# A change to a kernel

A Trainium2 kernel in Tile for eight cores. Each change is traced through the code before it is run; then its result is given, and at the end why.

## The inputs

From the reference program:

~~~python
kernel_name = 'mk_vit_tower_d1_tok_img1024_r4_eba820'
~~~

The reference program's inputs, by name, type and shape, before any split over the cores:

~~~text
x: bfloat16 [16, 3, 96, 96]
L0_tok_W: bfloat16 [256, 768]
L0_tok_b: bfloat16 [256]
L0_attn_proj_w: bfloat16 [2, 256, 1024]
L0_attn_proj_b: bfloat16 [2, 1024]
L0_attn_reto_w: bfloat16 [2, 256, 256]
L0_attn_reto_b: bfloat16 [2, 256]
L0_attn_ln1_g: bfloat16 [2, 256]
L0_attn_ln1_b: bfloat16 [2, 256]
L0_attn_ln2_g: bfloat16 [2, 256]
L0_attn_ln2_b: bfloat16 [2, 256]
L0_attn_ffn1_w: bfloat16 [2, 256, 1024]
L0_attn_ffn1_b: bfloat16 [2, 1024]
L0_attn_ffn2_w: bfloat16 [2, 1024, 256]
L0_attn_ffn2_b: bfloat16 [2, 256]
L0_attn_lnf_g: bfloat16 [256]
L0_attn_lnf_b: bfloat16 [256]
L0_ffn_clip_x: bfloat16 [1]
L0_ffn_clip_down: bfloat16 [1]
L0_ffn_w_gate: bfloat16 [704, 256]
L0_ffn_w_up: bfloat16 [704, 256]
L0_ffn_w_down: bfloat16 [256, 704]
~~~

## The kernel

This version passes the check below. Lines that stand in the diff are not repeated here, as marked.

~~~python
import base64
import ml_dtypes
import numpy as np
from concourse import mybir
F32, BF16, F16 = mybir.dt.float32, mybir.dt.bfloat16, mybir.dt.float16
ALU, AF, AX = mybir.AluOpType, mybir.ActivationFunctionType, mybir.AxisListType
_POS = (
    r"q-s|`Kv4=mJ1S~Fj_A%l($jc9F0ybw$KZcIVA%XTYJz${3-MCEPQPM5RIBa2IY2T$0KYfCso=;yUU_T3mvE`P`|*FjUIY5RZf9S="
    r"Za87TIcW2~2G@MQ)ny<)Z|NMr6-G)wOc+)^npb*1vIuZLKm4&idQdSxWu`d4_(Ti8WX)E;`te!6I7|jVfd4T+v;8+e7mk}g9OiSs"
    r"{wZL;?MC-L<WGJ-=*sH7aSnaI<JKBJ&+|q<Fd8AhfKF0A^@@5wN8N0{!aBk}u8erUIX`v2-2Z>SwoC^*jAov`%5ZZ(UnyKa@Sy^~"
    r">W0g{mgj0e6vKMIZxv2HE};Rx?!a6>_kS=yzim0c2!MP)&Auo;OO0Q>Ql5Xm7h7^ai|eGmxsPeTi=NTGZKQv{;dEHNB<TOXy1HGz"
    r"rSV`tfNk`?XJRftXKOn@Rb?qZwD3Pa)l8|p0rG#pPknbgi2r}Tis?*0Kyw+t9kWkA;inb9f8}MrIzHh(VXjj@6Zj857eIKwY7BZl"
    r"p%s5WSq!Z`ZS@2{!oylWG1m+}Dv^CZ?^$8L5A5<jq8|Z2%?w??oAO=17bgEcco%m+8svq(Fp+OR(R;K$q1;bDGHw+={UTC6J&k%l"
    r"0HqqeM$vyi>sJ%L16F;%aoQq1F3f+w8{T|B+p-@%eR-U|bii}Jhtwax%=t$@rO!V<!ip)sF>*V<8(S_v{$P7Q*{?x9;755s<q>JV"
    r"C%9HWv}FrFmJVP)HLCZ%aOd*AE?Z$g`OxCNY=UJ!54%mhNUeXr<_BRvgd6m}(%ZYfKqYQJDe-+jl#~HJOX<YEW>0KC_y2!Cv9W|Y"
    r"Rc#VI9M*roPqya1UWsHsM^90|MP(De(r|CTPA9d#j015$e4DI3F^oUI^VTUpVCDk9wE$ed3HEV6^*E=#7OQzb>s4Yt*oJ;T)Mneg"
    r"(vST<<7QqzL=kvDsqcKg)d3ejAh=Gywv%-~<eQMbek(pdgJCPbhC{Tw0{?%%Su(S}{myScniPLOFKw;8_bBeYT|<7q5(@*r-0E9D"
    r"tk;#kmdbQLh)Pqxbczta90^Om!t5JAX<vIjuqt>zO=Lhn{^2M;h52B=gHZIoZe(P?a!BVsJa^*0l9**b6fCbk0F7`zNI&Pi;^luo"
    r"WL<2(5~jqyv^S5vk6(X33R2fT-$H1=v-Ll}t6wR<o9lc(U0WVL<O51Sojx5uLVD4@-Ir;<1U-+w8pn0Nd2unnu!cClQK3{nQjiWm"
    r"HR~upHe5hIM>ILVL%cA*>MF^;g=uTQNRxKIWu=Ke0?qM05T{{3{A+c;w5X9jsQ+xeG?IV6?X7k{?d6C*"
)
def input_shard_spec():
    every = ("core_a", "core_b", "hbm")
    return {
        "x": (every, None, None, None),
        "L0_attn_ffn2_w": (None, every, None),
        "L0_ffn_w_gate": (every, None),
        "L0_ffn_w_up": (every, None),
        "L0_ffn_w_down": (every, None),
    }
def kernel(tc, ins, outs):
    nc = tc.nc
    L, T = 36, 72
    EPS = 1e-5
    pe, dve, act, pool, sp = nc.tensor, nc.vector, nc.scalar, nc.gpsimd, nc.sync
    out = outs[0]
    groups = [list(range(8))]
    ET = mybir.EngineType
    def mm(o, lhsT, rhs, start=False, stop=False):
        pe.matmul(o, lhsT=lhsT, rhs=rhs, start=start, stop=stop, skip_group_check=True)
    def bc(ap, shape, axis):
        return ap.unsqueeze(axis).broadcast_to(shape)
    pos = np.frombuffer(base64.b85decode("".join(_POS)), dtype=np.float32)
    pos_hi = pos.astype(ml_dtypes.bfloat16)
    pos_lo = (pos - pos_hi.astype(np.float32)).astype(ml_dtypes.bfloat16)
    par = ((np.arange(128) % 32) < 16).astype(ml_dtypes.bfloat16)
    one = np.ones(128, ml_dtypes.bfloat16)
    pos_rows = np.concatenate([pos_hi.reshape(2, 128), pos_lo.reshape(2, 128), par[None], (one - par)[None]], 0)
    n = np.arange(L)
    diff = n[None, :] - n[:, None]
    table = np.zeros((128, 576), np.float16)
    for img in range(2):
        for j in range(4):
            for c in range(2):
                for pr in range(2):
                    h = 2 * (c * 4 + j) + pr
                    gam = 1.0 - 2.0 ** (-5.0 - h)
                    d = np.where(diff >= 0, gam ** diff.astype(np.float64), 0.0)
                    o = j * 144 + c * 72 + pr * 36
                    table[img * 64 : img * 64 + L, o : o + L] = d
    table_d = nc.inline_tensor(table, name="decay")
    pos_d = nc.inline_tensor(pos_rows, name="pos_rows")
    with tc.sbuf_pool(name="sb", bufs=1) as sb, tc.psum_pool(name="ps", bufs=1) as ps:
# ... lines 64 to 70 stand in the diff
        def ct(ap):
            return ap.rearrange("p (c t) -> p c t", c=2)
        X = ct(X_[:, 0:144])
        def kmaj(ap):
            return ap.rearrange("(c p) n -> p c n", p=128)
        def rows(name):
            t = ins[name]
            if len(t.shape) == 2:
                return t[:, :].rearrange("l (c p) -> (l c) p", p=128)
            return t[:].rearrange("(c p) -> c p", p=128)
        xt = sb.tile([36, 16, 96], BF16, name="xt")
        w_tok = sb.tile([128, 2, 768], BF16, name="w_tok")
        v1 = sb.tile([32, 128], BF16, name="v1")
        v2 = sb.tile([36, 128], BF16, name="v2")
        tab = sb.tile([128, 576], F16, name="tab")
        w_proj = [sb.tile([128, 2, 1024], BF16, name=f"w_proj{l}") for l in range(2)]
        w_reto = [sb.tile([128, 2, 256], BF16, name=f"w_reto{l}") for l in range(2)]
        w_ffn1 = [sb.tile([128, 2, 1024], BF16, name=f"w_ffn1{l}") for l in range(2)]
        w_ffn2 = sb.tile([128, 2, 256], BF16, name="w_ffn2")
        pvrow = sb.tile([1, 2, 256], BF16, name="pvrow")
        wgu = sb.tile([88, 2, 256], BF16, name="wgu")
        wd = sb.tile([32, 704], BF16, name="wd")
# ... lines 93 to 108 stand in the diff
        sp.dma_start(out=wgu[:, 0, :], in_=ins["L0_ffn_w_gate"][:, :])
        sp.dma_start(out=wgu[:, 1, :], in_=ins["L0_ffn_w_up"][:, :])
        sp.dma_start(out=wd[:], in_=ins["L0_ffn_w_down"][:, :])
        sp.dma_start(out=w_reto[1][:], in_=kmaj(ins["L0_attn_reto_w"][1]))
        sp.dma_start(out=w_proj[1][:], in_=kmaj(ins["L0_attn_proj_w"][1]))
        sp.dma_start(out=w_ffn1[1][:], in_=kmaj(ins["L0_attn_ffn1_w"][1]))
        sp.dma_start(out=clips[:, 0:1], in_=ins["L0_ffn_clip_x"][:].partition_broadcast(128))
        sp.dma_start(out=clips[:, 1:2], in_=ins["L0_ffn_clip_down"][:].partition_broadcast(128))
        warm = sb.tile([128, 512], BF16, name="warm")
        dve.memset(warm[:], 0.0)
        o = 0
        for name, cnt in (
            (None, 6),
            ("L0_tok_b", 2),
            ("L0_attn_ln1_g", 4),
            ("L0_attn_ln1_b", 4),
            ("L0_attn_proj_b", 16),
        ):
            act.dma_start(out=v1[o : o + cnt], in_=pos_d[:, :] if name is None else rows(name))
            o += cnt
        P_HI, P_LO, PAR, TOKB, LN1G, LN1B, PROJB = 0, 2, 4, 6, 8, 12, 16
        o = 0
        for name, cnt in (
            ("L0_attn_ln2_g", 4),
            ("L0_attn_ln2_b", 4),
            ("L0_attn_reto_b", 4),
            ("L0_attn_ffn1_b", 16),
            ("L0_attn_ffn2_b", 4),
# ... lines 137 to 143 stand in the diff
        MS.__enter__()
        epst = sb.tile([128, 2], F32, name="epst")
        dve.memset(epst[:, 0:1], EPS)
        dve.memset(epst[:, 1:2], EPS * EPS)
        EPS_AP, EPS2_AP = epst[:, 0:1], epst[:, 1:2]
        def load_rsqrt():
            act.preload_act_table(AF.Abs_reciprocal_sqrt)
        def load_gelu():
            act.preload_act_table(AF.Gelu)
        def load_silu():
            act.preload_act_table(AF.Silu)
        load_rsqrt()
        oneh = sb.tile([128, 128], BF16, name="oneh")
        dve.memset(oneh[:], 1.0 / 256)
# ... lines 158 to 191 stand in the diff
        for half in range(2):
            xsrc = xt[:, half * 8 : half * 8 + 8, :].rearrange("p a (w b) -> p w a b", b=16)
            dve.tensor_copy(xr[:, half], xsrc)
# ... lines 195 to 209 stand in the diff
        vps = mtile([128, 32], BF16)
# ... lines 211 to 222 stand in the diff
        first = True
        for ec in range(2):
            for r in (P_HI, P_LO, TOKB):
                for kc in range(2):
                    mm(tps[:, ec, :], cen[:, kc, ec * 128 : ec * 128 + 128], cb(V1, r + kc), start=first)
                    first = False
# ... lines 229 to 237 stand in the diff
            sq = tile_ct("sq", BF16, "sq", 2)
            if copy is None:
                act.activation(sq[:], xc, AF.Square)
            else:
                dve.tensor_copy(copy[:], xc)
                dve.tensor_tensor(sq[:], xc, copy[:], ALU.mult)
            return sq
        def var_mm(sq):
            vp = mtile()
            for c in range(2):
                mm(vp[:, 0:T], oneh[:], sq[:, c, :], start=(c == 0), stop=(c == 1))
            return vp[:, 0:T]
        def rsq(var, scale, bias, name):
            r = sb.tile([128, T], F32, name=name, tag="rs", bufs=3)
            act.activation(r[:], var, AF.Abs_reciprocal_sqrt, scale=scale, bias=bias)
            return r
        def gain(xc, V, gcol):
            xg = tile_ct("xg", F32, "xg", 2)
            dve.tensor_tensor(xg[:], xc, bc(V[:, gcol : gcol + 2], [128, 2, T], 2), ALU.mult)
            return xg
# ... lines 258 to 322 stand in the diff
                for ec in range(2):
                    cs = s * 256 + ec * 128
                    for kc in range(2):
                        mm(o[:, ec, :], wp[:, kc, cs : cs + 128], xn[:, kc, :, 0:L], stop=(kc == 1))
        def real_vx(l, xn):
            wp = w_proj[l]
            for kc in range(2):
                mm(vv, xn[:, kc].rearrange("p i n -> p (i n)"), wp[:, kc, 512:768], stop=(kc == 1))
            for ec in range(2):
                cs = 768 + ec * 128
# ... lines 333 to 376 stand in the diff
            qsrc = qp.rearrange("p c (i n) -> p (c i) n", i=2)
            dve.tensor_tensor(
                qT[:].rearrange("p c i a n -> p (c i) a n"),
                bc(qsrc, [128, 4, 2, L], 2),
                V1[:, PAR : PAR + 2].unsqueeze(1).unsqueeze(3).broadcast_to([128, 4, 2, L]),
                ALU.mult,
            )
            act.copy(kT[:, :, :, 0:L], kp.rearrange("p c (i n) -> p c i n", i=2))
            vsrc = vv.rearrange("p (h a d) -> p h a d", a=2, d=16)
# ... lines 386 to 417 stand in the diff
                                    rv[32 * j : 32 * j + 32, i, c, :],
                                    vt[l][i * 64 : i * 64 + L, c * 4 + j, pr, :],
# ... lines 420 to 436 stand in the diff
            for b in range(2):
                for f in range(4):
                    fc = (b * 4 + f) * 128
                    for kc in range(2):
# ... lines 441 to 447 stand in the diff
                for ec in range(2):
                    mm(X[:, ec, :], w2e[:, k, l, ec * 128 : ec * 128 + 128], hT[:, k, :], stop=(k == 7))
        qgu = sb.tile([88, 2, 256], F16, name="qgu")
        qd = sb.tile([32, 704], F16, name="qd")
        mxs = sb.tile([88, 3], F32, name="mxs")
        inv = sb.tile([88, 3], F32, name="inv")
        scl = sb.tile([88, 3], F32, name="scl")
        def quant_weights():
            dve.memset(mxs[:], 1.0)
            dve.tensor_reduce(mxs[:, 0:2], wgu[:], axis=AX.X, op=ALU.max, apply_absolute_value=True)
            dve.tensor_reduce(mxs[0:32, 2:3], wd[:], axis=AX.X, op=ALU.max, apply_absolute_value=True)
            dve.tensor_scalar(scl[:], mxs[:], 1.0 / 127, None, ALU.mult)
            dve.reciprocal(inv[:], scl[:])
            for p, dst, src, o in (
                (88, qgu[:, 0, :], wgu[:, 0, :], 0), (88, qgu[:, 1, :], wgu[:, 1, :], 1), (32, qd[:], wd[:], 2)):
                pool.tensor_scalar(dst, src, inv[0:p, o : o + 1], 1536.0, ALU.mult, ALU.add)
                pool.tensor_scalar(dst, dst, -1536.0, scl[0:p, o : o + 1], ALU.add, ALU.mult)
        wqe = sb.tile([128, 8, 544], F16, name="wqe")
        def send_weights():
            dve.memset(shq[64:128, 512:544], 0.0)
            tq = mtile([128, 544], F16)
            for s in range(2):
                for kc in range(2):
                    o = (s * 2 + kc) * 88
                    pe.transpose(tq[:, o : o + 88], qgu[:, s, kc * 128 : kc * 128 + 128], idh[0:88, 0:88])
            for c in range(6):
                rr = 128 if c < 5 else 64
                pe.transpose(tq[0:rr, 352 + c * 32 : 384 + c * 32], qd[:, c * 128 : c * 128 + rr], idh[0:32, 0:32])
            act.copy(shq[:, 0:512], tq[:, 0:512])
            dve.tensor_copy(shq[0:64, 512:544], tq[0:64, 512:544])
            with tc.collective(replica_groups=groups, shared_outs=[wqe[:]], sems=1, stream="wq") as cc:
                (recv,) = cc.sems
# ... lines 480 to 486 stand in the diff
                dve.tensor_copy(
                    dst[:, :, 0:704].rearrange("p k (r j) -> p k r j", r=8),
                    wqe[:, :, s * 176 : s * 176 + 176].rearrange("p r (k j) -> p k r j", k=2),
# ... lines 490 to 509 stand in the diff
        tokf = tile_ct("tokf")
        gC = sb.tile([128, 2, 256], F16, name="gC")
        gcol = sb.tile([128, 2], F32, name="gcol")
        wms = sb.tile([128, 6], F16, name="wms")
        def tail_prep1():
            wmp = mtile()
            for k in range(6):
                for ec in range(2):
                    mm(wmp[:, k : k + 1], wslice(ec, k), oneh[:, 0:1], start=(k == 0 and ec == 0), stop=(ec == 1))
            dve.tensor_copy(wms[:], wmp[:, 0:6])
            dve.tensor_copy(gcol[:], V2[:, LNFG : LNFG + 2])
            for c in range(2):
                dve.tensor_scalar(gC[:, c, :], cen[:, c, :], gcol[:, c : c + 1], None, ALU.mult)
        def tail_prep2():
            mnp = mtile()
            mean = mnp[:, 0:T]
            first = True
            for r in (P_HI, P_LO, TOKB):
                for kc in range(2):
                    mm(mean, oneh[:], cb(V1, r + kc), start=first)
# ... lines 530 to 585 stand in the diff
        r = rsq(var, 1.0, EPS_AP, "rf")
        xnf = tile_ct("xnf", F16)
        dve.tensor_tensor(xnf[:], xc[:], bc(r[:], [128, 2, T], 1), ALU.mult)
        for ec in range(2):
            for kc in range(2):
                mm(Hv[:, ec, :], gC[:, kc, ec * 128 : ec * 128 + 128], xnf[:, kc, :], stop=(kc == 1))
        sq = square(Hv)
        habs = tile_ct("habs")
        act.activation(habs[:], Hv, AF.Abs)
        h2 = tile_ct("h2")
        dve.tensor_tensor(h2[:], xc[:], bc(r[:], [128, 2, T], 1), ALU.mult)
        var = var_mm(sq)
        place_weights()
        for half in range(2):
            for b, wT in ((0, wgT), (1, wuT)):
                for f in range(3):
                    fc = (half * 3 + f) * 128
                    for kc in range(2):
# ... lines 604 to 613 stand in the diff
            with tc.collective(replica_groups=groups, shared_outs=[every[:]], sems=1, stream=name) as cc:
                (recv,) = cc.sems
# ... lines 616 to 643 stand in the diff
        dve.tensor_tensor(sx[:], m1[:], s127[:, 0:1], ALU.mult)
        for half in range(2):
            for b, wT in ((0, wgT), (1, wuT)):
                for f in range(3):
                    fc = (half * 3 + f) * 128
                    for kc in range(2):
                        mm(gv(half, b)[:, f, :], wT[:, kc, fc : fc + 128], xq[:, kc, :], stop=(kc == 1))
        mine2 = sb.tile([1, 2], F32, name="mine2")
        m2p = sb.tile([128, 2], F32, name="m2p")
        for half in range(2):
            sl = slice(half * 3, half * 3 + 3)
            act.activation(gu[:, sl, :], gv(half, 0), AF.Silu, scale=sx[:])
            dve.tensor_tensor(hp[:, sl, :], gu[:, sl, :], gv(half, 1), ALU.mult)
            dve.tensor_reduce(
                m2p[:, half : half + 1], hp[:, sl, :], axis=AX.XY, op=ALU.max, apply_absolute_value=True)
        pool.tensor_reduce(mine2[:], m2p[:], axis=AX.C, op=ALU.max)
        osc = sb.tile([128, 1], F32, name="osc")
# ... lines 661 to 684 stand in the diff
        sp.dma_start(out=out[:, :, :].rearrange("(r i) t f -> (i t) r f", r=8), in_=every[:])
        MS.__exit__(None, None, None)
~~~

## The check

Each version is built for the chip and then run in the instruction-level simulator with its race detector on. The run must end, and the outputs must be finite and agree with the reference within bounds. A version can fail by a data race, a semaphore race, a deadlock, NaN or inf, wrong values, a read of memory that it has not written, or a refusal by the build. The simulator fills memory that was never written with NaN and refuses most reads of bytes that still belong to an earlier tile. Tile gives a tile its slot at its first write; tiles of one tag take their slots in the order in which the code first writes them, while other ready work may be reordered; a deadlock over slots is found when the kernel is built. The race detector takes semaphore waits and drains, with what follows from them, as order. Queue order serves between TensorE's matmuls and transposes, except in the row-tile case below; on another engine it does not order a compute instruction's write after an earlier compute instruction's read, whatever the distance. It also counts as data races, when nothing orders them, two engines on one PSUM bank and 32-partition quadrant, reads included; two matmuls from different row tiles of one tiling mode into one bank and quadrant; and two Pool instructions in which different Q7 cores both read or both write the same 16 partitions, the cores being counted from each operand's start partition. A wait on an engine's compute instruction covers its earlier compute instructions. Most reads of SBUF or PSUM bytes last written under another tensor's name are refused, padding included.

## Change 1, to the kernel above

~~~diff
--- before.py
+++ after.py
@@ -64,7 +64,8 @@
         def mtile(shape=(128, 512), dt=F32):
             return ps.tile(list(shape), dt, tag="M", name="M")
         SA = ps.tile([128, 2, 512], F32, name="SA")
-        SB = ps.tile([128, 2, 512], F32, name="SB")
+        B0 = ps.tile([128, 512], F32, name="B0")
+        B1 = ps.tile([128, 512], F32, name="B1")
         X_ = ps.tile([128, 512], F32, name="X")
         Q_ = ps.tile([128, 512], F32, name="Q")
         V_ = ps.tile([128, 512], F32, name="V")
@@ -93,16 +94,16 @@
         clips = sb.tile([128, 2], BF16, name="clips")
         sp.dma_start(out=xt[:], in_=ins["x"][:, :, :, :].rearrange("i c (h a) w -> (i c h) a w", a=16))
         id32 = sb.tile([128, 128], F32, name="id32")
-        pool.memset(id32[:], 1.0)
-        pool.affine_select(
+        dve.memset(id32[:], 1.0)
+        sel = pool.affine_select(
             out=id32[:], in_=id32[:], pattern=[[-1, 128]], compare_op=ALU.is_equal,
             fill=0.0, base=0, channel_multiplier=1,
         )
         for i in range(2):
             (act, sp)[i].dma_start(out=w_tok[:, i, :], in_=ins["L0_tok_W"][i * 128 : (i + 1) * 128, :])
         sp.dma_start(out=w_ffn2[:], in_=ins["L0_attn_ffn2_w"][:, :, :].rearrange("l p n -> p l n"))
+        sp.dma_start(out=w_reto[0][:], in_=kmaj(ins["L0_attn_reto_w"][0]))
         sp.dma_start(out=w_proj[0][:], in_=kmaj(ins["L0_attn_proj_w"][0]))
-        sp.dma_start(out=w_reto[0][:], in_=kmaj(ins["L0_attn_reto_w"][0]))
         sp.dma_start(out=tab[:], in_=table_d[:, :])
         sp.dma_start(out=pvrow[:], in_=ins["L0_attn_proj_b"][:, 512:768].unsqueeze(0))
         sp.dma_start(out=w_ffn1[0][:], in_=kmaj(ins["L0_attn_ffn1_w"][0]))
@@ -137,7 +138,8 @@
             ("L0_attn_lnf_g", 2),
             ("L0_attn_lnf_b", 2),
         ):
-            pool.dma_start(out=v2[o : o + cnt], in_=rows(name))
+            with tc.issue_after(sel.ins):
+                pool.dma_start(out=v2[o : o + cnt], in_=rows(name))
             o += cnt
         LN2G, LN2B, RETOB, FFN1B, FFN2B, LNFG, LNFB = 0, 4, 8, 12, 28, 32, 34
         MS = tc.manual_schedule(engines={ET.PE, ET.Activation, ET.DVE, ET.SP})
@@ -158,34 +160,37 @@
         cen = sb.tile([128, 2, 256], BF16, name="cen")
         dve.memset(cen[:], -1.0 / 256)
         negk = sb.tile([128, T], F16, name="negk")
-        dve.memset(negk[:], -1536.0)
         ones_b = sb.tile([1, 128], BF16, name="ones_b")
-        dve.memset(ones_b[:], 1.0)
         ones_f = sb.tile([1, 128], F32, name="ones_f")
-        dve.memset(ones_f[:], 1.0)
         idb = sb.tile([128, 128], BF16, name="idb")
         dve.tensor_copy(idb[:], id32[:])
         for c in range(2):
             dve.tensor_scalar(cen[:, c, c * 128 : c * 128 + 128], id32[:], -1.0 / 256, None, ALU.add)
         idh = sb.tile([128, 128], F16, name="idh")
-        dve.tensor_copy(idh[:], id32[:])
         vt = [sb.tile([128, 8, 2, 32], F16, name=f"vt{l}") for l in range(2)]
         xnb = [sb.tile([128, 2, 2, 64], F16, name=f"xn{i}") for i in range(2)]
         kTb = [sb.tile([128, 2, 2, 64], F16, name=f"kT{i}") for i in range(2)]
         colsT = [sb.tile([128, 128], F16, name=f"cols{l}") for l in range(2)]
         rowsT = [sb.tile([128, 128], F16, name=f"rows{l}") for l in range(2)]
-        for i in range(2):
-            (dve, pool)[i].memset(xnb[i][:], 0.0)
-            (dve, pool)[i].memset(kTb[i][:], 0.0)
-            pool.memset(vt[i][:], 0.0)
-            pool.memset(colsT[i][:], 0.0)
+        with tc.issue_after(sel.ins):
+            pool.memset(ones_b[:], 1.0)
+            pool.memset(ones_f[:], 1.0)
+            pool.memset(negk[:], -1536.0)
+            for i in range(2):
+                pool.memset(xnb[i][:], 0.0)
+                pool.memset(kTb[i][:], 0.0)
+                pool.memset(vt[i][:], 0.0)
+                pool.memset(colsT[i][:], 0.0)
         wgT = sb.tile([128, 2, 768], F16, name="wgT")
         wuT = sb.tile([128, 2, 768], F16, name="wuT")
         shq = sb.tile([128, 544], F16, name="shq")
         def pe_warm(cnt, nn=512):
             for _ in range(cnt):
-                mm(SB[:, 1, 0:nn], warm[:, 0:128], warm[:, 0:nn], start=True, stop=True)
+                mm(X_[:, 0:nn], warm[:, 0:128], warm[:, 0:nn], start=True, stop=True)
         pe_warm(5)
+        def fill(bank, cnt, nn=256):
+            for _ in range(cnt):
+                mm(bank[:, 0:nn], warm[:, 0:128], warm[:, 0:nn], start=True, stop=True)
         PT = sb.tile([128, 2, 6, 36], BF16, name="PT")
         ptp = mtile([128, 2, 6, 36], BF16)
         xr = sb.tile([36, 2, 6, 8, 16], BF16, name="xr")
@@ -195,15 +200,45 @@
             for w in range(6):
                 pe.transpose(ptp[:, half, w, :], xr[:, half, w].rearrange("p a b -> p (a b)"), idb[0:36, 0:36])
         dve.tensor_copy(PT[:], ptp[:])
-        pe_warm(2)
+        dve.tensor_copy(idh[:], id32[:])
+        pe_warm(1)
         def patch(k):
             c = k // 2
             return PT[:, k % 2].rearrange("p w (i c h) -> p c i h w", i=2, c=3)[:, c]
         def wslice(ec, k):
             s = (k % 2) * 384 + k // 2
             return w_tok[:, ec, s : s + 3 * 127 + 1 : 3]
+        w2e = sb.tile([128, 8, 2, 256], F16, name="w2e")
+        w2s = sb.tile([128, 2, 256], F16, name="w2s")
+        wrc = [sb.tile([128, 2, 256], F16, name=f"wrc{l}") for l in range(2)]
+        csum = sb.tile([128, 6], F32, name="csum")
+        cneg = sb.tile([128, 6], F32, name="cneg")
+        junk = sb.tile([128, 256], BF16, name="junk")
+        def act_sum(src, col):
+            act.activation(junk[:], src, AF.Copy, accum_out=csum[:, col : col + 1])
+        def sum_ffn2():
+            for l in range(2):
+                act_sum(w_ffn2[:, l, :], l)
+        def send_ffn2():
+            pool.tensor_scalar(cneg[:, 0:2], csum[:, 0:2], -1.0 / 256, 0.0, ALU.mult, ALU.add)
+            for l in range(2):
+                pool.tensor_scalar(w2s[:, l, :], w_ffn2[:, l, :], 1.0, cneg[:, l : l + 1], ALU.mult, ALU.add)
+            with tc.collective(replica_groups=groups, shared_outs=[w2e[:]], sems=1, stream="w2") as cc:
+                (recv,) = cc.sems
+                inc = cc.remote_dma_broadcast_einops(
+                    w2e[:].rearrange("p r l n -> p r (l n)"), w2s[:].rearrange("p l n -> p (l n)"),
+                    remote_sem=recv, repeat="R p f -> S p R f")
+                cc.wait_inc(recv, inc, acquire=[w2e[:]])
+        def sum_reto(l):
+            for c in range(2):
+                act_sum(w_reto[l][:, c, :], 2 + 2 * l + c)
+        def center_reto(l):
+            o = 2 + 2 * l
+            pool.tensor_scalar(cneg[:, o : o + 2], csum[:, o : o + 2], -1.0 / 256, 0.0, ALU.mult, ALU.add)
+            for c in range(2):
+                pool.tensor_scalar(wrc[l][:, c, :], w_reto[l][:, c, :], 1.0, cneg[:, o + c : o + c + 1], ALU.mult, ALU.add)
         WcT = sb.tile([128, 6, 256], F16, name="WcT")
-        wcp = [SA[:, 0, 0:256], SB[:, 0, 0:256], Q_[:, 0:256], V_[:, 0:256], SA[:, 0, 0:256], SB[:, 0, 0:256]]
+        wcp = [SA[:, 0, 0:256], B0[:, 0:256], Q_[:, 0:256], B1[:, 0:256], SA[:, 0, 0:256], B0[:, 0:256]]
         def wc_mm(k):
             for ec in range(2):
                 mm(wcp[k], wslice(ec, k), cen[:, ec, :], start=(ec == 0), stop=(ec == 1))
@@ -211,12 +246,17 @@
         pe.transpose(vps[:], v1[:], idb[0:32, 0:32])
         V1 = sb.tile([128, 32], BF16, name="V1")
         act.copy(V1[:], vps[:])
+        vps2 = mtile([128, 36], BF16)
+        V2 = sb.tile([128, 36], BF16, name="V2")
         for k in range(6):
             wc_mm(k)
             if k % 2:
                 act.copy(WcT[:, k, :], wcp[k])
+                if k == 1:
+                    sum_ffn2()
             else:
                 dve.tensor_copy(WcT[:, k, :], wcp[k])
+        send_ffn2()
         def cb(V, col, nn=T):
             return V[:, col : col + 1].broadcast_to([128, nn])
         tps = ct(X_[:, 0:144])
@@ -229,9 +269,7 @@
         for k in range(6):
             for ec in range(2):
                 mm(tps[:, ec, :], WcT[:, k, ec * 128 : ec * 128 + 128], patch(k), stop=(k == 5))
-        vps2 = mtile([128, 36], BF16)
         pe.transpose(vps2[:], v2[:], idb[0:36, 0:36])
-        V2 = sb.tile([128, 36], BF16, name="V2")
         def tile_ct(name, dt=F32, tag=None, bufs=1):
             return sb.tile([128, 2, T], dt, name=name, tag=tag or name, bufs=bufs)
         def square(xc, copy=None):
@@ -258,65 +296,35 @@
         def normed(xg, r, xn):
             rb = r[:].rearrange("p (i n) -> p i n", i=2).unsqueeze(1).broadcast_to([128, 2, 2, L])
             dve.tensor_tensor(xn[:, :, :, 0:L], xg[:].rearrange("p c (i n) -> p c i n", i=2), rb, ALU.mult)
-        w2e = sb.tile([128, 8, 2, 256], F16, name="w2e")
-        w2s = sb.tile([128, 2, 256], F16, name="w2s")
-        wrc = [sb.tile([128, 2, 256], F16, name=f"wrc{l}") for l in range(2)]
-        csum = sb.tile([128, 6], F32, name="csum")
-        cneg = sb.tile([128, 6], F32, name="cneg")
-        junk = sb.tile([128, 256], BF16, name="junk")
-        def act_sum(src, col):
-            act.activation(junk[:], src, AF.Copy, accum_out=csum[:, col : col + 1])
-        def send_ffn2():
-            for l in range(2):
-                act_sum(w_ffn2[:, l, :], l)
-            pool.tensor_scalar(cneg[:, 0:2], csum[:, 0:2], -1.0 / 256, 0.0, ALU.mult, ALU.add)
-            for l in range(2):
-                pool.tensor_scalar(w2s[:, l, :], w_ffn2[:, l, :], 1.0, cneg[:, l : l + 1], ALU.mult, ALU.add)
-            with tc.collective(replica_groups=groups, shared_outs=[w2e[:]], sems=1, stream="w2") as cc:
-                (recv,) = cc.sems
-                inc = cc.remote_dma_broadcast_einops(
-                    w2e[:].rearrange("p r l n -> p r (l n)"), w2s[:].rearrange("p l n -> p (l n)"),
-                    remote_sem=recv, repeat="R p f -> S p R f")
-                cc.wait_inc(recv, inc, acquire=[w2e[:]])
-        def center_reto(l):
-            o = 2 + 2 * l
-            for c in range(2):
-                act_sum(w_reto[l][:, c, :], o + c)
-            pool.tensor_scalar(cneg[:, o : o + 2], csum[:, o : o + 2], -1.0 / 256, 0.0, ALU.mult, ALU.add)
-            for c in range(2):
-                pool.tensor_scalar(wrc[l][:, c, :], w_reto[l][:, c, :], 1.0, cneg[:, o + c : o + c + 1], ALU.mult, ALU.add)
         qp = ct(Q_[:, 0:144])
-        kp = ct(SB[:, 1, 0:144])
+        kp = ct(B1[:, 0:144])
         vv = V_[:, 0:256]
         xo2 = V_[:, 256:400]
         xo = ct(xo2)
         def row_bias(o, l, r0col, cnt, start=False):
             sel = idh[:, r0col : r0col + cnt]
             mm(o, rowsT[l][:], bc(sel, [128, cnt, T], 2), start=start)
-        R_F, R_RETO, R_FFN2, R_Q, R_K, R_XO = 0, 8, 10, 12, 14, 16
+        def x_bias(r0col):
+            for ec in range(2):
+                for kc in range(2):
+                    mm(X[:, ec, :], cen[:, kc, ec * 128 : ec * 128 + 128], cb(V2, r0col + kc))
         def pre_v(l):
             wp, b1 = w_proj[l], LN1B + 2 * l
             mm(vv, ones_b[:, 0:128], pvrow[:, l, :], start=True)
             for kc in range(2):
                 mm(vv, cb(V1, b1 + kc, 128), wp[:, kc, 512:768])
-        def pre_x(l):
-            if l:
-                row_bias(xo, l, R_XO, 2)
-            else:
-                direct(xo, 768, 6, False)
-        def direct(o, base, pcol, start):
+        def direct(l, o, base, pcol, start):
             for ec in range(2):
                 cs = base + ec * 128
-                mm(o[:, ec, :], idb[:], cb(V1, PROJB + pcol + ec), start=start and ec == 0)
-                for kc in range(2):
-                    mm(o[:, ec, :], w_proj[0][:, kc, cs : cs + 128], cb(V1, LN1B + kc))
-        def pre_qk(l):
-            if l:
-                row_bias(qp, l, R_Q, 2, True)
-                row_bias(kp, l, R_K, 2, True)
-            else:
-                direct(qp, 0, 0, True)
-                direct(kp, 256, 2, True)
+                mm(o[:, ec, :], idb[:], cb(V1, PROJB + 8 * l + pcol + ec), start=start and ec == 0)
+                for kc in range(2):
+                    mm(o[:, ec, :], w_proj[l][:, kc, cs : cs + 128], cb(V1, LN1B + 2 * l + kc))
+        def pre_x(l):
+            direct(l, xo, 768, 6, False)
+        def pre_q(l):
+            direct(l, qp, 0, 0, True)
+        def pre_k(l):
+            direct(l, kp, 256, 2, True)
         def real_qk(l, xn):
             wp = w_proj[l]
             for s, o in ((0, qp), (1, kp)):
@@ -333,44 +341,26 @@
                 for kc in range(2):
                     mm(xo[:, ec, :], wp[:, kc, cs : cs + 128], xn[:, kc, :, 0:L], stop=(kc == 1))
         cpend = {}
-        def cols_mm(l):
-            cp = mtile()
-            cpend[l] = cp
-            jobs = []
-            for f in range(8):
-                for kc in range(2):
-                    jobs.append((f, w_ffn1[l][:, kc, f * 128 : f * 128 + 128], V2, LN2B + 2 * l + kc))
-            for r, src in ((R_RETO, RETOB), (R_FFN2, FFN2B)):
-                for ec in range(2):
-                    for kc in range(2):
-                        jobs.append((r + ec, cen[:, kc, ec * 128 : ec * 128 + 128], V2, src + 2 * l + kc))
-            if l:
-                for r, cs in ((R_Q, 0), (R_K, 256), (R_XO, 768)):
-                    for ec in range(2):
-                        for kc in range(2):
-                            c0 = cs + ec * 128
-                            jobs.append((r + ec, w_proj[l][:, kc, c0 : c0 + 128], V1, LN1B + 2 * l + kc))
-            for i, (c, w, V, v) in enumerate(jobs):
-                mm(cp[:, c : c + 1], w, V[:, v : v + 1], start=(i == 0), stop=True)
+        def cols_mm(l, half):
+            if half == 0:
+                cpend[l] = mtile()
+            cp = cpend[l]
+            for f in range(half * 4, half * 4 + 4):
+                for kc in range(2):
+                    mm(cp[:, f : f + 1], w_ffn1[l][:, kc, f * 128 : f * 128 + 128],
+                       V2[:, LN2B + 2 * l + kc : LN2B + 2 * l + kc + 1], start=(f == 0 and kc == 0), stop=True)
         def cols_evac(l):
-            cp, co = cpend[l], colsT[l]
-            dve.tensor_tensor(co[:, 0:8], cp[:, 0:8], V2[:, FFN1B + 8 * l : FFN1B + 8 * l + 8], ALU.add)
-            dve.tensor_copy(co[:, 8:12], cp[:, 8:12])
-            if l:
-                pb = PROJB + 8
-                dve.tensor_tensor(co[:, 12:16], cp[:, 12:16], V1[:, pb : pb + 4], ALU.add)
-                dve.tensor_tensor(co[:, 16:18], cp[:, 16:18], V1[:, pb + 6 : pb + 8], ALU.add)
+            dve.tensor_tensor(
+                colsT[l][:, 0:8], cpend[l][:, 0:8], V2[:, FFN1B + 8 * l : FFN1B + 8 * l + 8], ALU.add)
         def cols_rows(l):
             rp = mtile([128, 128], F16)
             pe.transpose(rp[:], colsT[l][:], idh[:])
             return rp
-        def rows_evac(l, rp, eng):
-            if eng is act:
-                act.copy(rowsT[l][:], rp[:])
-            else:
-                dve.tensor_copy(rowsT[l][:], rp[:])
-        def attention(l, xn, bg1=None):
-            real_qk(l, xn)
+        def rows_evac(l, rp):
+            dve.tensor_copy(rowsT[l][:], rp[:])
+        def attention(l, xn):
+            if l == 0:
+                mm(X_[:, 0:144], id32[:], x0[:].rearrange("p c t -> p (c t)"), start=True)
             real_vx(l, xn)
             qT = sb.tile([128, 2, 2, 2, L], F16, name="qT", tag="qT", bufs=2)
             kT = kTb[l]
@@ -386,32 +376,33 @@
             dve.tensor_copy(vt[l][:, :, 0, 0:16], vsrc[:, :, 0, :])
             act.copy(vt[l][:, :, 1, 16:32], vsrc[:, :, 1, :])
             gt = tile_ct("gt", F32, "gt", 2)
+            if l:
+                load_silu()
             act.activation(gt[:].rearrange("p c t -> p (c t)"), xo2, AF.Silu)
+            if l:
+                act.activation(sg[:], clips[:], AF.Tanh, scale=0.5)
             load_rsqrt()
             SM = sb.tile([128, 4, 144], F16, name="SM", tag="SM", bufs=2)
             Dv = tab[:].rearrange("p (j f) -> p j f", j=4)
-            for jh, S in ((0, SA), (1, SB)):
-                js = slice(2 * jh, 2 * jh + 2)
-                for j in range(2):
-                    for c in range(2):
-                        for i in range(2):
-                            jj = 2 * jh + j
-                            mm(
-                                S[i * 64 : i * 64 + 64, j, c * 72 : c * 72 + 72],
-                                kT[32 * jj : 32 * jj + 32, c, i, :],
-                                qT[32 * jj : 32 * jj + 32, c, i].rearrange("p a n -> p (a n)"),
-                                start=True, stop=True,
-                            )
-            for jh, S in ((0, SA), (1, SB)):
-                js = slice(2 * jh, 2 * jh + 2)
-                dve.tensor_tensor(SM[:, js], S[:, :, 0:144], Dv[:, js], ALU.mult)
-            if bg1:
-                bg1()
-            row_bias(X, l, R_RETO, 2)
+            Sj = [SA[:, 0, :], SA[:, 1, :], B0[:], B1[:]]
+            for j in range(4):
+                for c in range(2):
+                    for i in range(2):
+                        mm(
+                            Sj[j][i * 64 : i * 64 + 64, c * 72 : c * 72 + 72],
+                            kT[32 * j : 32 * j + 32, c, i, :],
+                            qT[32 * j : 32 * j + 32, c, i].rearrange("p a n -> p (a n)"),
+                            start=True, stop=True,
+                        )
+            dve.tensor_tensor(SM[:, 0:2], SA[:, :, 0:144], Dv[:, 0:2], ALU.mult)
+            dve.tensor_tensor(SM[:, 2], B0[:, 0:144], Dv[:, 2], ALU.mult)
+            dve.tensor_tensor(SM[:, 3], B1[:, 0:144], Dv[:, 3], ALU.mult)
+            cols_mm(l, 0)
+            x_bias(RETOB + 2 * l)
             rv = SA[:, 0:2, 0:72].rearrange("p i (c n) -> p i c n", c=2)
-            for jh in range(2):
+            def ret(js):
                 for i in range(2):
-                    for j in (2 * jh, 2 * jh + 1):
+                    for j in js:
                         for c in range(2):
                             for pr in range(2):
                                 mm(
@@ -420,17 +411,19 @@
                                     SM[i * 64 : i * 64 + L, j, c * 72 + pr * 36 : c * 72 + pr * 36 + 36],
                                     start=(pr == 0), stop=(pr == 1),
                                 )
+            ret((0, 1))
+            ret((2, 3))
             ga = tile_ct("ga", F16, "ga", 2)
             dve.tensor_tensor(
                 ga[:].rearrange("p c (i n) -> p i c n", i=2), rv,
                 gt[:].rearrange("p c (i n) -> p i c n", i=2), ALU.mult,
             )
-            row_bias(Fv[0], l, R_F, 4, True)
+            cols_mm(l, 1)
+            cols_evac(l)
             for ec in range(2):
                 for kc in range(2):
                     mm(X[:, ec, :], wrc[l][:, kc, ec * 128 : ec * 128 + 128], ga[:, kc, :], stop=(kc == 1))
-            row_bias(Fv[1], l, R_F + 4, 4, True)
-        Fv = [s[:, 0, 0:288].rearrange("p (f t) -> p f t", f=4) for s in (SB, SA)]
+        Fv = [b.rearrange("p (f t) -> p f t", f=4) for b in (B0[:, 0:288], SA[:, 0, 0:288])]
         def ffn(l, xn, bg=None):
             w1 = w_ffn1[l]
             hT = sb.tile([128, 8, T], F16, name="hT", tag="hT", bufs=2)
@@ -441,7 +434,7 @@
                         mm(Fv[b][:, f, :], w1[:, kc, fc : fc + 128], xn[:, kc, :, 0:L], stop=(kc == 1))
                 act.activation(hT[:, b * 4 : b * 4 + 4, :], Fv[b], AF.Gelu)
             load_rsqrt()
-            row_bias(X, l, R_FFN2, 2)
+            x_bias(FFN2B + 2 * l)
             if bg:
                 bg()
             for k in range(8):
@@ -480,7 +473,7 @@
                 inc = cc.remote_dma_broadcast_einops(wqe[:], shq[:], remote_sem=recv, repeat="R p f -> S p R f")
                 cc.wait_inc(recv, inc, acquire=[wqe[:]])
         def gv(half, b):
-            return (SA, SB)[half][:, b, 0:216].rearrange("p (f t) -> p f t", f=3)
+            return (B0[:], B1[:], X_[:], V_[:])[half * 2 + b][:, 0:216].rearrange("p (f t) -> p f t", f=3)
         def place_weights():
             for s, dst in ((0, wgT), (1, wuT)):
                 pool.memset(dst[:, :, 704:768], 0.0)
@@ -490,20 +483,6 @@
                 )
         def wdT(c):
             return wqe[:, :, 352 + c * 32 : 384 + c * 32]
-        pre_v(0)
-        pre_x(0)
-        sq = square(tps)
-        xg = gain(tps, V1, LN1G)
-        var0 = var_mm(sq)
-        dve.tensor_copy(V2[:], vps2[:])
-        tokc = tile_ct("tokc")
-        dve.tensor_copy(tokc[:], tps)
-        r01 = rsq(var0, 1.0 + EPS, EPS2_AP, "r01")
-        pre_qk(0)
-        normed(xg, r01, xnb[0])
-        r0 = rsq(var0, 1.0, EPS_AP, "r0")
-        load_silu()
-        x0 = tile_ct("x0")
         sg = sb.tile([128, 2], F32, name="sg")
         s127 = sb.tile([128, 2], F32, name="s127")
         i127 = sb.tile([128, 2], F32, name="i127")
@@ -530,56 +509,71 @@
                     first = False
             for k in range(6):
                 mm(mean, wms[:, k : k + 1].broadcast_to([128, 128]), patch(k), stop=(k == 5))
+            return mean
+        def tail_prep3(mean):
             dve.tensor_tensor(tokf[:], tokc[:], bc(mean, [128, 2, T], 1), ALU.add)
             dve.tensor_tensor(tokf[:], tokf[:], bc(V2[:, LNFB : LNFB + 2], [128, 2, T], 2), ALU.add)
             dve.tensor_scalar(s127[:], sg[:], 0.5 / 127, 0.5 / 127, ALU.mult, ALU.add)
             dve.reciprocal(i127[:], s127[:])
-        def start_x():
-            dve.tensor_tensor(x0[:], tokc[:], bc(r0[:], [128, 2, T], 1), ALU.mult)
-            mm(X_[:, 0:144], id32[:], x0[:].rearrange("p c t -> p (c t)"), start=True)
-            cols_evac(0)
-            rows_evac(0, cols_rows(0), dve)
+        pre_v(0)
+        pre_x(0)
+        sq = square(tps)
+        xg = gain(tps, V1, LN1G)
+        pre_q(0)
+        var0 = var_mm(sq)
+        tokc = tile_ct("tokc")
+        dve.tensor_copy(tokc[:], tps)
+        r01 = rsq(var0, 1.0 + EPS, EPS2_AP, "r01")
+        pre_k(0)
+        normed(xg, r01, xnb[0])
+        r0 = rsq(var0, 1.0, EPS_AP, "r0")
+        load_silu()
+        sum_reto(0)
+        center_reto(0)
+        x0 = tile_ct("x0")
+        dve.tensor_copy(V2[:], vps2[:])
+        dve.tensor_tensor(x0[:], tokc[:], bc(r0[:], [128, 2, T], 1), ALU.mult)
         def ln2(l, bg=None):
             sq = square(X)
             xg = gain(X, V2, LN2G + 2 * l)
+            rp = cols_rows(l)
             var = var_mm(sq)
+            rows_evac(l, rp)
             if bg:
                 bg()
+            for b in range(2):
+                row_bias(Fv[b], l, b * 4, 4, True)
             r = rsq(var, 1.0, EPS_AP, "r2")
             load_gelu()
             normed(xg, r, xnb[1])
-        cols_mm(0)
-        send_ffn2()
-        center_reto(0)
-        attention(0, xnb[0], start_x)
-        ln2(0, lambda: cols_mm(1))
-        ffn(0, xnb[1])
-        cols_evac(1)
+        real_qk(0, xnb[0])
+        attention(0, xnb[0])
+        ln2(0)
+        ffn(0, xnb[1], lambda: (pre_q(1), pre_k(1)))
         quant_weights()
-        rows_evac(1, cols_rows(1), dve)
+        tail_prep1()
         xf = tile_ct("xf", F32, "xf", 2)
         sq = square(X, xf)
         xg = gain(xf[:], V1, LN1G + 2)
         pre_v(1)
+        var = var_mm(sq)
         pre_x(1)
-        pre_qk(1)
-        var = var_mm(sq)
+        r = rsq(var, 1.0, EPS_AP, "r1")
+        sum_reto(1)
         center_reto(1)
-        r = rsq(var, 1.0, EPS_AP, "r1")
-        load_silu()
-        act.activation(sg[:], clips[:], AF.Tanh, scale=0.5)
         normed(xg, r, xnb[0])
+        real_qk(1, xnb[0])
         attention(1, xnb[0])
-        ln2(1)
-        tail_prep1()
-        ffn(1, xnb[1], send_weights)
-        tail_prep2()
+        ln2(1, send_weights)
+        mean = []
+        ffn(1, xnb[1], lambda: mean.append(tail_prep2()))
+        tail_prep3(mean[0])
         xc = tile_ct("xcf")
         sq = square(X, xc)
         H = Q_
         Hv = ct(H[:, 0:144])
+        mm(H[:, 0:144], id32[:], tokc[:].rearrange("p c t -> p (c t)"), start=True)
         var = var_mm(sq)
-        mm(H[:, 0:144], id32[:], tokc[:].rearrange("p c t -> p (c t)"), start=True)
         for ec in range(2):
             for kc in range(2):
                 mm(Hv[:, ec, :], cen[:, kc, ec * 128 : ec * 128 + 128], cb(V2, LNFB + kc))
@@ -604,10 +598,10 @@
                         mm(gv(half, b)[:, f, :], wT[:, kc, fc : fc + 128], negk[:], start=(f == 0 and kc == 0))
         rz = rsq(var, 1.0, EPS_AP, "rz")
         load_silu()
-        z = tile_ct("z")
+        z, za = tile_ct("z"), tile_ct("za")
         m1p = sb.tile([128, 1], F32, name="m1p")
         dve.tensor_tensor_reduce(
-            out=z[:], in0=habs[:], in1=bc(rz[:], [128, 2, T], 1), op0=ALU.mult, op1=ALU.max,
+            out=za[:], in0=habs[:], in1=bc(rz[:], [128, 2, T], 1), op0=ALU.mult, op1=ALU.max,
             scale=1.0, scalar=0.0, accum_out=m1p[:])
         def global_max(name, mine, cnt, shadow):
             every = sb.tile([1, 8, cnt], F32, name=name + "every")
@@ -616,28 +610,25 @@
                 inc = cc.remote_dma_broadcast_einops(every[:], mine[:], remote_sem=recv, repeat="R p f -> S p R f")
                 cc.wait_inc(recv, inc, acquire=[every[:]])
             shadow()
-            mm(V_[:, 0 : 8 * cnt], ones_f[:], every[:].rearrange("p r f -> p (r f)"), start=True, stop=True)
+            gp = mtile()
+            mm(gp[:, 0 : 8 * cnt], ones_f[:], every[:].rearrange("p r f -> p (r f)"), start=True, stop=True)
             gm = sb.tile([128, 1], F32, name=name + "gm")
-            dve.reduce_max(gm[:], V_[:, 0 : 8 * cnt], axis=AX.X)
+            dve.reduce_max(gm[:], gp[:, 0 : 8 * cnt], axis=AX.X)
             gi = sb.tile([128, 1], F32, name=name + "gi")
             dve.reciprocal(gi[:], gm[:])
             return gm, gi
         zs = tile_ct("zs")
         h2t = sb.tile([T, 256], F32, name="h2t")
         def shadow1():
-            dve.scalar_tensor_tensor(
-                zs[:].rearrange("p c t -> p (c t)"), H[:, 0:144], i127[:, 0:1],
-                rz2[:].rearrange("p c t -> p (c t)"), ALU.mult, ALU.mult)
-            for c in range(2):
-                dve.scalar_tensor_tensor(h2[:, c, :], h2[:, c, :], gcol[:, c : c + 1], tokf[:, c, :], ALU.mult, ALU.add)
-        rz2 = tile_ct("rz2")
-        act.copy(rz2[:], bc(rz[:], [128, 2, T], 1))
+            dve.tensor_tensor(z[:], Hv, bc(rz[:], [128, 2, T], 1), ALU.mult)
+            dve.tensor_scalar(zs[:], z[:], i127[:, 0:1], None, ALU.mult)
         mine1 = sb.tile([1, 1], F32, name="mine1")
         pool.tensor_reduce(mine1[:], m1p[:], axis=AX.C, op=ALU.max)
         m1, i1 = global_max("ex1", mine1, 1, shadow1)
+        xr_ = tile_ct("xr_", F16)
         xq = tile_ct("xq", F16)
-        dve.tensor_scalar(zs[:], zs[:], i1[:], 127.0, ALU.mult, ALU.min)
-        dve.tensor_scalar(xq[:], zs[:], -128.0, 1536.0, ALU.max, ALU.add)
+        dve.tensor_scalar(xr_[:], zs[:], i1[:], 1536.0, ALU.mult, ALU.add)
+        dve.tensor_scalar(xq[:], xr_[:], 1408.0, 1663.0, ALU.max, ALU.min)
         hp = sb.tile([128, 6, T], F32, name="hp")
         gu = sb.tile([128, 6, T], F32, name="gu")
         sx = sb.tile([128, 1], F32, name="sx")
@@ -661,24 +652,31 @@
         h2p = mtile([T, 256], F32)
         def shadow2():
             dve.tensor_scalar(hp[:], hp[:], i127[:, 1:2], None, ALU.mult)
+            for c in range(2):
+                dve.scalar_tensor_tensor(h2[:, c, :], h2[:, c, :], gcol[:, c : c + 1], tokf[:, c, :], ALU.mult, ALU.add)
             dve.tensor_scalar(osc[:], sx[:], s127[:, 1:2], None, ALU.mult)
             for c in range(6):
                 mm(O[0:T, 0:256], negk[:], wdT(c), start=(c == 0))
             for c in range(2):
                 pe.transpose(h2p[:, c * 128 : c * 128 + 128], h2[:, c, :], id32[:])
             act.copy(h2t[:], h2p[:])
-        O = Q_
+        O = SA[:, 0, :]
         m2, i2 = global_max("ex2", mine2, 2, shadow2)
+        hr = sb.tile([128, 6, T], F16, name="hr")
         hq = sb.tile([128, 6, T], F16, name="hq")
-        dve.tensor_scalar(hp[:], hp[:], i2[:], 127.0, ALU.mult, ALU.min)
-        dve.tensor_scalar(hq[:], hp[:], -128.0, 1536.0, ALU.max, ALU.add)
+        for h3 in range(2):
+            sl = slice(h3 * 3, h3 * 3 + 3)
+            dve.tensor_scalar(hr[:, sl], hp[:, sl], i2[:], 1536.0, ALU.mult, ALU.add)
+        for h3 in range(2):
+            sl = slice(h3 * 3, h3 * 3 + 3)
+            dve.tensor_scalar(hq[:, sl], hr[:, sl], 1408.0, 1663.0, ALU.max, ALU.min)
         dve.tensor_tensor(osc[:], osc[:], m2[:], ALU.mult)
         for c in range(6):
             mm(O[0:T, 0:256], hq[:, c, :], wdT(c), stop=(c == 5))
         fin = sb.tile([T, 256], BF16, name="fin")
         dve.scalar_tensor_tensor(fin[:], O[0:T, 0:256], osc[0:T, :], h2t[:], ALU.mult, ALU.add)
         every = sb.tile([T, 8, 256], BF16, name="every")
-        with tc.collective(replica_groups=groups, shared_outs=[every[:]], sems=1, stream="out") as cc:
+        with tc.collective(replica_groups=groups, shared_outs=[every[:]], sems=1, stream="w2") as cc:
             (recv,) = cc.sems
             inc = cc.remote_dma_broadcast_einops(every[:], fin[:], remote_sem=recv, repeat="R p f -> S p R f")
             cc.wait_inc(recv, inc, acquire=[every[:]])
~~~

### Trace

**Step 1. The diff in order.**
- PSUM: `SB` (two banks) becomes `B0` and `B1`, one bank each.
- Prologue: `id32` memset moves to DVE; `w_proj[0]` and `w_reto[0]` loads swap; the v2 loads, on Pool already, are put behind `sel`, and the memsets of `negk`, `ones_b`, `ones_f`, `xnb[0]` and `kTb[0]` go to Pool behind it.
- `pe_warm` targets `X_`; `fill` is added; `idh` copy moves after `PT`.
- `w2e`, `w2s`, `wrc`, `csum`, `cneg` and their helpers move up; `wcp` banks change; `sum_ffn2` and `send_ffn2` run around the `WcT` loop.
- `vps2` and `V2` are declared before the loop; the transpose into `vps2` stays after the token matmuls.
- Biases: `direct` serves both layers; `x_bias` replaces two row biases; `cols_mm` is split in halves.
- Attention: start of `X` moves in; four score banks `Sj`; `ret`; Silu loads move.
- `gv` uses `B0`, `B1`, `X_`, `V_`.
- Main order: `V2` copy goes behind `normed`; `ln2` gets `cols_rows` and `rows_evac`; `send_weights` becomes the `bg` of `ln2(1)`; `tail_prep2` is split from `tail_prep3`.
- Tail: `za`, `xr_`, `hr`, magic-number rounding, `gp = mtile()`, `O` in `SA`, stream `"w2"` for the output.

**Step 2. PSUM count.** `SA` is 128 x 2 x 512 F32, 4 KiB per partition, two banks. `B0`, `B1`, `X_`, `Q_`, `V_` take five. Tag `M` takes its slots from `tc.psum_pool(name="ps", bufs=1)`, and `mtile` passes no `bufs`, so it has one slot. The sum is 8 of 8 banks. It fits, and every `mtile` shares one physical bank.

**Step 3. Prologue.** `dve.memset(id32[:], 1.0)` then `affine_select` on Pool is a tracked dependency; both operands are SBUF, legal for Pool. `idh` is now written after `PT`; its first printed user, `cols_rows`, comes far later. `xnb`, `kTb`, `vt` and `colsT` are still all zeroed, now on Pool, before `normed` and the attention copies write them. `pe_warm` into `X_` is overwritten by the token group, whose first matmul has `start=True`. No fault here.

**Step 4. `WcT` loop.** k=0 uses `SA[:,0]`, k=1 `B0`, k=2 `Q_`, k=3 `B1`, k=4 `SA`, k=5 `B0`. Reuse at k=4 and k=5 waits for the copies of k=0 and k=1. `sum_ffn2` writes `csum[:, 0:2]`, which `send_ffn2` reads on Pool afterwards. The DVE-free path is closed by tracked dependencies.

**Step 5. The `M` slot around `vps2`.** Question: does the holder of the one slot always get its last reader before the next holder is needed? First writes in code order are `ptp`, `vps`, `vps2` (`pe.transpose(vps2[:], v2[:], idb[0:36, 0:36])`), then `vp` of `var0 = var_mm(sq)`.

The only reader of `vps2` printed is `dve.tensor_copy(V2[:], vps2[:])`. In the old code the DVE order was `gain`, `V2` copy, `tokc` copy, `normed`. The copy needed nothing from `var0`, so `vps2` was released and `var_mm` went on.

In the new code the DVE order is:
1. `xg = gain(tps, V1, LN1G)`
2. `dve.tensor_copy(tokc[:], tps)`
3. `normed(xg, r01, xnb[0])`, a DVE multiply
4. `dve.tensor_copy(V2[:], vps2[:])`

Item 3 reads `r01`, which ACT makes by `rsq(var0, 1.0 + EPS, ...)` from `vp`. `vp` is written by PE into slot `M`. That slot is released only when item 4 has read `vps2`.

**Step 6. Can item 4 run ahead of item 3?** `tc.manual_schedule(engines={ET.PE, ET.Activation, ET.DVE, ET.SP})` is entered by `MS.__enter__()` before all this and left at the kernel's end. DVE is named in it and Pool is not, so the DVE stream is taken in written order. A free scheduler could hoist item 4, since only the transpose feeds it, but the manual one leaves it behind `normed`. The Trainium skill does state that VectorE's queue is strict FIFO, so the hardware does not hoist it either. PE cannot write `vp` first, as tiles of one tag take slots in write order.

The cycle is: `normed` waits on `r01`, `r01` on `var_mm`, `var_mm` on the release of `vps2`, the release on the `V2` copy, and the copy on `normed` before it on DVE. Every edge has a printed line.

**Step 7. `ln2`, same tag.** `rp = cols_rows(l)` holds `M`; `var_mm(sq)` waits on `rows_evac(l, rp)`. DVE runs `gain`, then `rows_evac`, and neither needs `var`. That place closes.

With `bg=send_weights` in `ln2(1, ...)`: `vp` is held until `r = rsq(var, 1.0, EPS_AP, "r2")` on ACT. `send_weights` comes before it and asks for `tq = mtile([128, 544], F16)`, 1088 bytes, in the same slot. Its transposes wait for `vp`'s release. `act.copy(shq[:, 0:512], tq[:, 0:512])` waits for the transposes and stands ahead of `rsq` on ACT. That is a second cycle of the same kind: ACT copy, PE transposes, ACT `rsq` behind the copy. The old `bg` of `ln2(0)`, `cols_mm(1)`, put nothing on ACT, so it could not close this cycle.

**Step 8. Other `M` holders.** `cols_mm(l, 0)` holds the slot through `ret` until `cols_evac`; no other `mtile` lies between. `mean` from `tail_prep2` is read by `tail_prep3` before the next `var_mm`, and DVE between needs no new `M` tile. In the tail, `h2p` is first written in `shadow2`, and `gp` follows it after `act.copy(h2t[:], h2p[:])`. These close.

**Step 9. Remaining places.** `Sj` gives j=0 to 3 four different banks, so row tiles no longer share a bank in the scores. `gv` banks are dead by then: `X_` is last read by `square(X, xc)`, `V_` by the gate. For rounding, 1536 plus a value in F16 has unit spacing from 1024 to 2048, and clamping to 1408 and 1663 equals -128 and 127. `z` and `zs` read one PSUM input each. The output's stream `"w2"` comes after the earlier exchange on it; stream reuse rules are not in the printed lines.

**Step 10. Forecast.** Two cycles over the single `M` slot were found. The earlier one, `vps2` held behind `normed`, is met first and holds on every schedule that keeps DVE in written order. The second, in `ln2(1)`, has the same ground. What remains open is only whether the manual schedule keeps that order strictly. The expected failure is a deadlock found at build.

Verdict before the run: it deadlocks (chance of passing: 8 in 100).

### Result

The version deadlocked.

~~~text
concourse.bass_interp.DeadlockException: Deadlock detected!
Tile M_322 (needed by I-323, InstMatmult from kernel.py::40) is waiting for a slot of tag 'M' (without tag= or offset=, a tile's tag is its name) of pool 'ps' (bufs=1); all of that tag's slots are held by M_235.
If the tiles on a line above must be live at the same time, raise bufs= for their tag or give some of them another tag.
Core 0, ins I-324, InstMatmult from kernel.py::40 deadlocked waiting for instruction I-323, InstMatmult from kernel.py::40 to start in instruction I-324
Core 0, ins I-328, InstActivation from kernel.py::290 deadlocked waiting for instruction I-324, InstMatmult from kernel.py::40 to complete in instruction I-328
Core 0, ins I-329, InstMatmult from kernel.py::40 deadlocked waiting for instruction I-324, InstMatmult from kernel.py::40 to start in instruction I-329
Core 0, ins I-334, InstMatmult from kernel.py::40 deadlocked waiting for instruction I-331, InstMatmult from kernels/kernel.
~~~

## Trying a fix

Steps 5 and 6 found it: `M_322` is `vp` of `var0`, written first by I-323, and I-328, at line 290, is the `rsq` for `r01`. `M_235` is `vps2`, whose `V2` copy stands behind `normed`. Step 7's second cycle, `tq` in `ln2(1, send_weights)`, is mended too.

~~~diff
--- before.py
+++ after.py
@@ -522,4 +522,5 @@
         pre_q(0)
         var0 = var_mm(sq)
+        dve.tensor_copy(V2[:], vps2[:])
         tokc = tile_ct("tokc")
         dve.tensor_copy(tokc[:], tps)
@@ -532,5 +533,4 @@
         center_reto(0)
         x0 = tile_ct("x0")
-        dve.tensor_copy(V2[:], vps2[:])
         dve.tensor_tensor(x0[:], tokc[:], bc(r0[:], [128, 2, T], 1), ALU.mult)
         def ln2(l, bg=None):
@@ -540,9 +540,9 @@
             var = var_mm(sq)
             rows_evac(l, rp)
-            if bg:
-                bg()
             for b in range(2):
                 row_bias(Fv[b], l, b * 4, 4, True)
             r = rsq(var, 1.0, EPS_AP, "r2")
+            if bg:
+                bg()
             load_gelu()
             normed(xg, r, xnb[1])
~~~

The `V2` copy now needs only the transpose, so `vps2` leaves the slot before `normed` waits. In `ln2(1)`, `rsq` reads `vp` before ACT reaches the copy out of `tq`, and `tq` is emptied before `tail_prep2` asks for the slot. No space is added. The other `M` holders close when recounted. What remains is a fault that the deadlock hid, chiefly the output's reuse of stream `"w2"`; it lowers the odds moderately. Chance of passing: 77 in 100.

The patched version passed the check.

The run confirms that both moves together give a build that ends and outputs within bounds; the patched version was not run on a chip. It cures the fault by reordering and keeps the rest of the change. It gives up the late `V2` copy: the `tokc` copy now stands behind it, so behind the v2 loads. `normed` depended on those loads already, since `var_mm` follows the `vps2` transpose on PE. In `ln2(1)`, `normed` stands behind the DVE memset and copy of `send_weights`, as it did in change 1. The move of `bg()` was not tested alone.

## Why change 1 failed

One slot serves tag `M`, and a tile gives it back only after its last reader. The single slot comes from `bufs=1` and `mtile`, and the message confirms it. That DVE keeps the written order follows from `tc.manual_schedule(... ET.DVE ...)` and the outcome.

Before the change the `V2` copy stood ahead of `normed` on DVE, and the only background work in `ln2` was `cols_mm(1)`, which put nothing on ACT ahead of `rsq`.

On a chip. The build stops while the instructions are being ordered, so no program exists and nothing reaches a chip.

The trace in hindsight. Steps 5 and 6 decided it. The result settles step 10's doubt whether the written DVE order is kept. Two statements of step 9 are false. One is "`z` and `zs` read one PSUM input each"; `zs` reads `z[:]`, an SBUF tile, so it reads none. The other is "row tiles no longer share a bank in the scores": before the change `SA` and `SB` were `[128, 2, 512]` F32, one bank per `j`, so the four row tiles already had four banks. Step 9's output stream was left open; the patched version keeps `stream="w2"` there and passes. Step 7's second cycle follows from the code, but no run showed it: the failing build stopped at the first, and the patched version has neither, since the `V2` copy stands ahead of `normed` and `bg()` stands after `rsq` there.

To carry over. When a change moves the evacuation of a PSUM tile on a manually scheduled engine, or puts work on another tile of its tag ahead of that evacuation, find the tile that takes the slot next. Check that nothing ahead of the evacuation on its engine depends on that next tile, directly or through other engines.
